# A change to a kernel

A Trainium2 kernel in raw Bass. Each change is traced through the code before it is run; then its result is given, and at the end why.

## The kernel

This version passes the check below. Parts that the changes do not touch are left out, as marked.

~~~python
from contextlib import ExitStack
import concourse.bass as bass
from concourse import mybir
P = 128
F32 = mybir.dt.float32
F32R = mybir.dt.float32r
F16 = mybir.dt.float16
U8 = mybir.dt.uint8
ALU = mybir.AluOpType
ACT = mybir.ActivationFunctionType
AX_X = mybir.AxisListType.X
QMAX = 127.0
HALF_BIAS = 1536.0
ROUND = 1.5 * 2.0 ** 23 + 0x6600
TINY = 1.2e-38
def adaln_ffn(nc, x, cond, fside, conv_w, cond_w, ffn0_w, w0, b0, w1, b1, w2, b2, mix_w, mix_b,
              ffn1_w, ffn1_scale, out):
    B, C, L = x.shape
    D = cond.shape[1]
    _, CG, TAPS = conv_w.shape
    G = C // CG
    NK = w2.shape[1]
    NB = P // C
    NT = B // NB
    LC = L // P
    PAD = TAPS // 2
    SH = 2
    MS = (TAPS + 1) // SH
    CH = C // 2
    GH = G // 2
    NR = P // (CH * SH)
    HL = L // SH
    XW = L + 2 * PAD
# ... lines 34 to 43 stand in the diff
    with ExitStack() as ctx:
        def sb(name, shape, dt=F32):
            return ctx.enter_context(nc.sbuf_tensor(name, shape, dt))
        def sem(name):
            return ctx.enter_context(nc.semaphore(name))
        ident = sb("ident", [P, P])
        ident_h = sb("ident_h", [P, P], F16)
# ... lines 51 to 63 stand in the diff
        bias_col = sb("bias_col", [P, 2, NT])
        cond_raw = sb("cond_raw", [B, D])
        cond_w_raw = sb("cond_w_raw", [C, D])
        cond_T = sb("cond_T", [D, B])
        cond_wT = sb("cond_wT", [D, C, SH])
        q_raw = sb("q_raw", [P, LC, L])
        q_round = sb("q_round", [P, LC, L])
        q_max = sb("q_max", [P, 3, LC])
# ... lines 72 to 78 stand in the diff
        w0_sb = sb("w0_sb", [D, P])
        w1_sb = sb("w1_sb", [P, P])
        w2_sb = sb("w2_sb", [P, NK])
        b0_col = sb("b0_col", [P, 1])
        b1_col = sb("b1_col", [P, 1])
        b2_rows = sb("b2_rows", [B, NK])
        mixk = sb("mixk", [NK, C, C])
        mixb = sb("mixb", [NK, C])
        hid = sb("hid", [P, 2, B])
        att = sb("att", [B, 3, NK])
        att_s = sb("att_s", [B, 4])
        att_T = sb("att_T", [NK, B])
        aggb = sb("aggb", [B, 2, C], F32R)
# ... lines 92 to 98 stand in the diff
        row_both = sb("row_both", [P, 2, 2, 2])
        c_scale = sb("c_scale", [P, 2, 2, 2])
        c_inv = sb("c_inv", [P, 2, 2, 2])
        n_scale = sb("n_scale", [P, 2, 2, 2])
        n_high = sb("n_high", [P, 2, 2])
        a_scale = sb("a_scale", [P, NT])
        rounded = sb("rounded", [P, 4, 2, HL])
        xq = sb("xq", [P, 2, 4 * P], F16)
        xr = sb("xr", [P, 4, L])
        delta = sb("delta", [P, 2, L], F16)
        x1 = sb("x1", [P, NX1, L])
        z = sb("z", [P, 2, L])
        z_hi = sb("z_hi", [P, NH, L], F32R)
# ... lines 112 to 124 stand in the diff
        q_in = [sem(f"q_in{a}") for a in range(LC)]
        sign_in = sem("sign_in"); scale_in = sem("scale_in")
        w0_in = sem("w0_in"); b0_in = sem("b0_in"); w1_in = sem("w1_in"); b1_in = sem("b1_in")
        w2_in = sem("w2_in"); b2_in = sem("b2_in"); mixk_in = sem("mixk_in"); mixb_in = sem("mixb_in")
        cond_turned = sem("cond_turned"); cond_copied = sem("cond_copied")
        spread_ready = sem("spread_ready"); conv_turned = sem("conv_turned"); conv_copied = sem("conv_copied")
        ctx_ready = sem("ctx_ready"); fside_copied = sem("fside_copied"); bias_copied = sem("bias_copied")
        h_mm = sem("h_mm"); h_ready = sem("h_ready")
        logits_mm = sem("logits_mm"); soft_step = sem("soft_step"); exp_ready = sem("exp_ready")
        att_ready = sem("att_ready"); att_turned = sem("att_turned"); att_copied = sem("att_copied")
        aggb_mm = sem("aggb_mm"); aggb_hi = sem("aggb_hi"); aggb_lo = sem("aggb_lo"); aggb_rows = sem("aggb_rows")
# ... lines 136 to 146 stand in the diff
        xq_ready = sem("xq_ready"); ffn0_done = sem("ffn0_done"); delta_ready = sem("delta_ready")
        x1_ready = sem("x1_ready"); mix_done = sem("mix_done"); z_ready = sem("z_ready")
        hi_ready = sem("hi_ready"); lo_ready = sem("lo_ready"); ffn1_done = sem("ffn1_done")
        res_ready = sem("res_ready")
        def need(eng, s, value):
# ... lines 152 to 158 stand in the diff
            return FIN[C * ol:C * (ol + 1), :].rearrange("p (o t b) -> p b t o", o=OH, b=NB)[:, b]
        block = ctx.enter_context(nc.Block())
# ... lines 161 to 171 stand in the diff
            def store(t):
                sp.wait_ge(res_ready, t + 1)
                sp.dma_start(out_rows[P * t:P * (t + 1), :], res[:, t % 4, :]).then_inc(stored[t % 4], 16)
            sp.wait_ge(pad_zeroed, 1)
            sp.dma_start(conv_pad[:, :, 1:1 + TAPS], conv_w).then_inc(conv_in, 16)
# ... lines 177 to 206 stand in the diff
        def _(pe):
            def warm(n):
# ... lines 209 to 215 stand in the diff
                pe.wait_ge(h_ready, 1)
                pe.wait_ge(w1_in, 16)
                pe.matmul(SMALL[:, B:2 * B], w1_sb[:], hid[:, 0, :], start=True, stop=True).then_inc(h_mm, 1)
            def logits():
                pe.wait_ge(h_ready, 2)
                pe.wait_ge(w2_in, 16)
                pe.matmul(SMALL[0:B, 2 * B:2 * B + NK], hid[:, 1, :], w2_sb[:], start=True, stop=True)\
                  .then_inc(logits_mm, 1)
            def ffn0_weights(a):
                pe.wait_ge(q_rounded, a + 1)
                need(pe, wq_ready, a - 1)
                for ih in range(2):
                    for p in range(2):
                        first = 4 * P * ih + 2 * p
                        mm = pe.transpose(QTURN[a % 2].bitcast(F16)[:, P * (2 * ih + p):P * (2 * ih + p + 1)],
# ... lines 231 to 239 stand in the diff
                pe.transpose(SMALL[0:NK, 3 * B:4 * B], att[:, 2, :], ident[0:B, 0:B]).then_inc(att_turned, 1)
            def mixing_weights():
                pe.wait_ge(att_copied, 1)
# ... lines 243 to 249 stand in the diff
                                   start=True, stop=True)
                mm.then_inc(agg_mm, 1)
            def spread_bias(n, last_turn):
                pe.wait_ge(aggb_rows, 32)
# ... lines 254 to 282 stand in the diff
                if t in (4, 5, 6):
                    pe.wait_ge(bc_copied, t - 2)
                for g in range(2):
                    for ih in range(2):
                        first = 2 * P * ih
                        turned = TURN[:, 2 * P * ih:2 * P * (ih + 1)].rearrange("i (p j g o) -> i g p j o", p=SH, j=NB, g=2)
                        mm = pe.matmul(turned[:, g], rounded[:, t % 4, g, :].bitcast(F16)[:, first:first + 2 * P:2],
                                       ident_p[:], start=True, stop=True)
                mm.then_inc(turn_done, 1)
            def ffn0_tile(t):
                pe.wait_ge(xq_ready, t + 1)
                need(pe, delta_ready, t)
                for c in range(LC):
                    mm = pe.matmul(ACC, xq[:, t % 2, P * c:P * (c + 1)], wq[:, c, :], start=(c == 0), stop=(c == LC - 1))
                mm.then_inc(ffn0_done, 1)
            def mix_tile(t):
                pe.wait_ge(x1_ready, t + 1)
                need(pe, z_ready, t)
                for c in range(LC):
                    mm = pe.matmul(Z[:, P * c:P * (c + 1)], x1[:, t % NX1, P * c:P * (c + 1)], mix[:, t, :],
                                   start=True, stop=True)
                mm.then_inc(mix_done, 1)
            def ffn1_tile(t):
                pe.wait_ge(hi_ready, t + 1)
                need(pe, res_ready, t)
                for c in range(LC):
                    pe.matmul(FIN, z_hi[:, t % NH, P * c:P * (c + 1)], sign[:, c, :], start=(c == 0), stop=False)
                pe.wait_ge(lo_ready, t + 1)
                for c in range(LC):
                    mm = pe.matmul(FIN, z_lo[:, t % NH, P * c:P * (c + 1)], sign[:, c, :], start=False,
                                   stop=(c == LC - 1))
# ... lines 314 to 374 stand in the diff
                    ffn1_tile(t - 5)
                if t in (5, 6, 7):
                    spread_bias(t - 4, t - 2)
                if 2 <= t - 2 < NT:
                    ffn0_tile(t - 2)
                if 1 <= t - 3 < NT:
                    mix_tile(t - 3)
# ... lines 382 to 424 stand in the diff
            def softmax_first():
                dve.wait_ge(logits_mm, 1)
                dve.wait_ge(b2_in, 16)
                dve.tensor_tensor(att[:, 0, :], SMALL[0:B, 2 * B:2 * B + NK], b2_rows[:], ALU.add).then_inc(soft_step, 1)
                dve.wait_ge(soft_step, 1)
                dve.tensor_reduce(att_s[:, 0:1], att[:, 0, :], AX_X, ALU.max).then_inc(soft_step, 1)
                dve.wait_ge(soft_step, 2)
                dve.tensor_scalar(att_s[:, 1:2], att_s[:, 0:1], -1.0, None, ALU.mult).then_inc(soft_step, 1)
            def softmax_second():
                dve.wait_ge(exp_ready, 1)
                dve.reciprocal(att_s[:, 3:4], att_s[:, 2:3]).then_inc(soft_step, 1)
                dve.wait_ge(soft_step, 4)
                dve.tensor_scalar(att[:, 2, :], att[:, 1, :], att_s[:, 3:4], None, ALU.mult).then_inc(att_ready, 1)
            def attention_copy():
                dve.wait_ge(att_turned, 1)
                dve.tensor_copy(att_T[:], SMALL[0:NK, 3 * B:4 * B]).then_inc(att_copied, 1)
            def mixed_bias():
# ... lines 442 to 444 left out
                dve.tensor_tensor(aggb[:, 1, :], SMALL[0:B, 4 * B:4 * B + C], aggb[:, 0, :].bitcast(F32), ALU.subtract)\
                   .then_inc(aggb_lo, 1)
            def mixing_weights():
                dve.wait_ge(mix_zeroed, 1)
                dve.wait_ge(agg_mm, 1)
                for b in range(NB):
                    last = dve.tensor_copy(mix_block(b, OL - 1), agg_block(b, OL - 1))
# ... lines 452 to 458 stand in the diff
            def scales(t, n):
                q, hs = t // 2 % 2, slice(t % 2, t % 2 + n)
                flat = lambda a: a[:, q, hs, :].rearrange("r h g -> r (h g)")
                done = t + n
                dve.wait_ge(max_done, done)
                dve.stream_shuffle(flat(row_swap), flat(row_max), [i ^ 1 for i in range(32)]).then_inc(swap_done, n)
                dve.wait_ge(swap_done, done)
                dve.scalar_tensor_tensor(out=flat(row_both), in0=flat(row_max), scalar=QMAX * TINY, in1=flat(row_swap),
                                         op0=ALU.max, op1=ALU.max).then_inc(both_done, n)
                dve.wait_ge(both_done, done)
                dve.tensor_scalar(flat(c_scale), flat(row_both), 1.0 / QMAX, None, ALU.mult).then_inc(cscale_done, n)
                dve.wait_ge(cscale_done, done)
                dve.reciprocal(flat(c_inv), flat(c_scale)).then_inc(cinv_done, n)
                dve.stream_shuffle(flat(n_scale), flat(c_scale), [2 * (i % 16) for i in range(32)]).then_inc(nscale_done, n)
                dve.wait_ge(nscale_done, done)
                dve.tensor_scalar(n_high[:, q, hs], n_scale[:, q, hs, 1], low_high[:, 1:2], None, ALU.mult)\
                   .then_inc(nhigh_done, n)
# ... lines 476 to 489 stand in the diff
                need(dve, x1_ready, t - 1)
                dve.scalar_tensor_tensor(out=delta[:, t % 2, :], in0=ACC, scalar=a_scale[:, t:t + 1],
                                         in1=w_scale[:], op0=ALU.mult, op1=ALU.mult).then_inc(delta_ready, 1)
            def mix_bias(t):
                dve.wait_ge(mix_done, t + 1)
                dve.wait_ge(bc_copied, t // 4 + 1)
                need(dve, hi_ready, t - 1)
                need(dve, lo_ready, t - 1)
                dve.tensor_tensor(z[:, t % 2, :].rearrange("p (c r) -> p c r", c=LC),
                                  Z.rearrange("p (c r) -> p c r", c=LC),
                                  aggb_bc[:, t:t + 1, :].to_broadcast([P, LC, P]), ALU.add).then_inc(z_ready, 1)
            def result(t):
                dve.wait_ge(ffn1_done, t + 1)
                need(dve, stored[t % 4], 16 * (t // 4))
# ... lines 504 to 571 stand in the diff
                act.activation(hid[:, n, :], SMALL[:, B * n:B * (n + 1)], ACT.Gelu, bias=bias).then_inc(h_ready, 1)
            def ffn0_weights(a):
                act.wait_ge(q_turned, a + 1)
                act.activation(wq[:, :, P * a:P * (a + 1)],
                               QTURN[a % 2].bitcast(F16)[:, 0:L].rearrange("p (c f) -> p c f", c=LC),
                               ACT.Identity, bias=half_col[:, 0:1]).then_inc(wq_ready, 1)
            def exponentials():
                act.wait_ge(soft_step, 3)
                act.activation(att[:, 1, :], att[:, 0, :], ACT.Exp, bias=att_s[:, 1:2],
                               accum_out=att_s[:, 2:3]).then_inc(exp_ready, 1)
            def mixing_weights():
                act.wait_ge(mix_zeroed, 1)
                act.wait_ge(agg_mm, 1)
                for ol in range(OL - 1):
                    for b in range(NB):
                        last = act.activation(mix_block(b, ol), agg_block(b, ol), ACT.Copy)
                last.then_inc(agg_copied, 1)
            def spread_bias(n):
# ... lines 590 to 603 stand in the diff
                act.activation(xq[:, t % 2, :], TURN, ACT.Identity, bias=half_col[:, 0:1])\
                   .then_inc(xq_ready, 1)
            def high_part(t):
# ... lines 607 to 640 stand in the diff
            pool.wait_ge(ident_part, 1)
            nc.gpsimd.affine_select(out=ident[:], in_=ident[:], compare_op=ALU.not_equal, fill=1.0, base=0,
                                    pattern=[[-1, P]], channel_multiplier=1).then_inc(ident_ready, 1)
            nc.gpsimd.memset(group_mask[:], 1.0).then_inc(mask_part, 1)
            pool.wait_ge(mask_part, 1)
            nc.gpsimd.affine_select(out=group_mask[:], in_=group_mask[:], compare_op=ALU.is_ge, fill=0.0, base=0,
                                    pattern=[[-CG, G]], channel_multiplier=1).then_inc(mask_part, 1)
            pool.wait_ge(mask_part, 2)
# ... lines 649 to 660 stand in the diff
              .then_inc(ident_h_ready, 1)
            nc.gpsimd.memset(row_mask[:], 1.0).then_inc(rowm_part, 1)
            pool.wait_ge(rowm_part, 1)
            nc.gpsimd.affine_select(out=row_mask[:], in_=row_mask[:], compare_op=ALU.is_ge, fill=0.0, base=0,
                                    pattern=[[-CH, 2 * NR]], channel_multiplier=1).then_inc(rowm_part, 1)
# ... lines 666 to 678 stand in the diff
                need(pool, res_ready, t - NX1 + 1)
                nc.gpsimd.tensor_tensor(x1[:, t % NX1, :], xr[:, t % 4, :], delta[:, t % 2, :], ALU.add)\
                  .then_inc(x1_ready, 1)
            def low_part(t):
                pool.wait_ge(hi_ready, t + 1)
# ... lines 684 to 697 stand in the diff
def kernel(**inputs):
    import numpy as _np
# ... lines 700 to 716 left out
~~~

## The check

Each version is built for the chip and then run in the instruction-level simulator with its race detector on. The run must end, and the outputs must be finite and agree with the reference within bounds. A version can fail by a data race, a semaphore race, a deadlock, NaN or inf, wrong values, a read of memory that it has not written, or a refusal by the build. The simulator fills memory that was never written with NaN and refuses most reads of bytes that still belong to an earlier tile.

## Change 1, to the kernel above

~~~diff
--- before.py
+++ after.py
@@ -34,10 +34,10 @@
     OL = P // C
     OH = C // OL
     NQ = B * C // 512
-    NX = 3
+    NX = 2
     NX1 = 6
     NH = 3
-    WARM = (9, 3, 3)
+    WARM = (7, 3)
     assert D == P and CH * SH == C and NR == 4 and MS * SH == TAPS + 1 and NT == 16 and NQ == 4
     x_rows = x.rearrange("b c l -> (b c) l")
     out_rows = out.rearrange("b c l -> (b c) l")
@@ -51,13 +51,14 @@
         ones = sb("ones", [P, P])
         ones_r = sb("ones_r", [2, P], F32R)
         half_col = sb("half_col", [P, 1])
+        table_col = sb("table_col", [P, 2])
         group_mask = sb("group_mask", [C, G])
-        in_half = sb("in_half", [C, GH])
+        fold = sb("fold", [C, CH])
         row_mask = sb("row_mask", [P, 2 * NR])
         low_high = sb("low_high", [P, 2])
         ident_p = sb("ident_p", [P, P], F16)
         conv_pad = sb("conv_pad", [C, CG, TAPS + 3])
-        conv_spread = sb("conv_spread", [C, SH, MS, GH, CG, SH])
+        conv_spread = sb("conv_spread", [C, SH, MS, G, CG, SH])
         conv_st = sb("conv_st", [P, MS, CH, SH])
         fside_row = sb("fside_row", [1, C])
         fside_rep = sb("fside_rep", [1, C, SH])
@@ -72,7 +73,6 @@
         q_inv = sb("q_inv", [P, LC])
         wq = sb("wq", [P, LC, L], F16)
         w_scale = sb("w_scale", [P, L])
-        w_diag = sb("w_diag", [P, LC, P])
         sign_raw = sb("sign_raw", [P, LC, L], U8)
         sign = sb("sign", [P, LC, L], F32R)
         scale_col = sb("scale_col", [P, 1])
@@ -92,7 +92,7 @@
         aggb_row = sb("aggb_row", [2, B * C], F32R)
         aggb_bc = sb("aggb_bc", [P, NT, P])
         mix = sb("mix", [P, NT, P])
-        xs = sb("xs", [P, NX, NB, XW])
+        xs = sb("xs", [P, NX, 2, NB, XW])
         ysb = sb("ysb", [P, 4, 2, HL])
         row_max = sb("row_max", [P, 2, 2, 2])
         row_swap = sb("row_swap", [P, 2, 2, 2])
@@ -112,13 +112,13 @@
         z_lo = sb("z_lo", [P, NH, L], F32R)
         res = sb("res", [P, 4, L])
         ps = ctx.enter_context(nc.psum_tensor("ps", [P, 8, 512], F32))
-        Y = [ps[:, r, 0:HL] for r in range(NR)]
+        Y = [ps[:, r, :] for r in range(NR)]
         TURN, ACC, Z, FIN = ps[:, 4, :], ps[:, 5, :], ps[:, 6, :], ps[:, 7, :]
         SMALL = Z
-        QTURN = [ACC, FIN]
+        QTURN = [ACC, TURN]
         warm_set = sem("warm_set"); pads_set = sem("pads_set"); consts_set = sem("consts_set")
         ident_part = sem("ident_part"); ident_ready = sem("ident_ready"); ident_h_ready = sem("ident_h_ready")
-        mask_part = sem("mask_part"); mask_ready = sem("mask_ready"); half_ready = sem("half_ready")
+        mask_part = sem("mask_part"); mask_ready = sem("mask_ready"); fold_ready = sem("fold_ready"); gelu_table = sem("gelu_table")
         rowm_part = sem("rowm_part"); rowm_ready = sem("rowm_ready"); low_high_ready = sem("low_high_ready")
         mix_zeroed = sem("mix_zeroed"); sign_ready = sem("sign_ready"); pad_zeroed = sem("pad_zeroed")
         cond_in = sem("cond_in"); cond_w_in = sem("cond_w_in"); conv_in = sem("conv_in"); fside_in = sem("fside_in")
@@ -136,11 +136,11 @@
         agg_mm = sem("agg_mm"); agg_copied = sem("agg_copied"); bc_mm = sem("bc_mm"); bc_copied = sem("bc_copied")
         q_maxima = sem("q_maxima"); q_scales = sem("q_scales"); q_floored = sem("q_floored")
         q_inverted = sem("q_inverted"); q_rounded = sem("q_rounded"); q_turned = sem("q_turned")
-        wq_ready = sem("wq_ready"); diag_ready = sem("diag_ready"); wsc_mm = sem("wsc_mm"); wsc_ready = sem("wsc_ready")
-        x_in = [[sem(f"x_in{s}{h}") for h in range(2)] for s in range(NX)]
+        wq_ready = sem("wq_ready"); wsc_mm = sem("wsc_mm"); wsc_ready = sem("wsc_ready")
+        x_in = [[sem(f"x_in{s}{q}") for q in range(2)] for s in range(NX)]
         xr_in = [sem(f"xr_in{s}") for s in range(4)]
         stored = [sem(f"stored{s}") for s in range(4)]
-        conv_done = sem("conv_done"); y_ready = sem("y_ready"); max_done = sem("max_done")
+        pair_done = sem("pair_done"); conv_done = sem("conv_done"); y_ready = sem("y_ready"); max_done = sem("max_done")
         swap_done = sem("swap_done"); both_done = sem("both_done"); cscale_done = sem("cscale_done")
         cinv_done = sem("cinv_done"); nscale_done = sem("nscale_done"); nhigh_done = sem("nhigh_done")
         ascale_done = sem("ascale_done"); quant_done = sem("quant_done"); turn_done = sem("turn_done")
@@ -152,7 +152,7 @@
             if value > 0:
                 eng.wait_ge(s, value)
         def slot(t):
-            return (t // 2) % NX
+            return t // 4 % NX
         def mix_block(b, ol):
             return mix[C * b:C * (b + 1), :, C * b + ol:C * (b + 1):OL]
         def agg_block(b, ol):
@@ -161,11 +161,11 @@
         @block.sync
         def _(sp):
             def load_x(t):
-                need(sp, conv_done, t - 2 * NX + 1)
-                h = t % 2
+                need(sp, conv_done, t // 4 - NX + 2)
+                q, h = t // 2 % 2, t % 2
                 for s in range(SH):
-                    sp.dma_start(xs[64 * h + s:64 * (h + 1):SH, slot(t), :, PAD - s:PAD - s + L],
-                                 x[NB * t:NB * (t + 1)].rearrange("b c l -> c b l")).then_inc(x_in[slot(t)][h], 16)
+                    sp.dma_start(xs[64 * h + s:64 * (h + 1):SH, slot(t), q, :, PAD - s:PAD - s + L],
+                                 x[NB * t:NB * (t + 1)].rearrange("b c l -> c b l")).then_inc(x_in[slot(t)][q], 16)
             def load_rows(t):
                 need(sp, x1_ready, t - 3)
                 sp.dma_start(xr[:, t % 4, :], x_rows[P * t:P * (t + 1), :]).then_inc(xr_in[t % 4], 16)
@@ -177,30 +177,27 @@
             sp.wait_ge(pads_set, 2)
             load_x(0)
             load_x(1)
-            sp.dma_start(mixk[:], mix_w).then_inc(mixk_in, 16)
-            sp.dma_start(mixb[:], mix_b).then_inc(mixb_in, 16)
+            for a in range(LC):
+                sp.dma_start(q_raw[:, a, :], ffn0_w[P * a:P * (a + 1), :]).then_inc(q_in[a], 16)
+            load_x(2)
+            load_x(3)
             load_rows(0)
             sp.dma_start(sign_raw[:], ffn1_w.rearrange("(a p) f -> p a f", p=P)).then_inc(sign_in, 16)
-            load_x(2)
-            load_x(3)
-            sp.dma_start(scale_col[:], ffn1_scale.partition_broadcast(P)).then_inc(scale_in, 16)
             load_rows(1)
             load_x(4)
             load_x(5)
+            load_x(6)
+            load_x(7)
             load_rows(2)
             load_rows(3)
-            sp.wait_ge(aggb_lo, 1)
-            for h in range(2):
-                sp.dma_start(aggb_row[h:h + 1, :].bitcast(F32).rearrange("a (b o) -> a b o", b=B),
-                             aggb[:, h, :].bitcast(F32)).then_inc(aggb_rows, 16)
-            for t in range(2, NT + 6):
-                if t % 2 == 0 and t + 4 < NT:
+            sp.dma_start(scale_col[:], ffn1_scale.partition_broadcast(P)).then_inc(scale_in, 16)
+            for t in range(4, NT + 5):
+                if t + 4 < NT:
                     load_x(t + 4)
-                    load_x(t + 5)
-                if 4 <= t + 1 < NT:
-                    load_rows(t + 1)
-                if 0 <= t - 6 < NT:
-                    store(t - 6)
+                if t < NT:
+                    load_rows(t)
+                if 0 <= t - 5 < NT:
+                    store(t - 5)
             for s in range(4):
                 sp.wait_ge(stored[s], 16 * (NT // 4))
         @block.tensor
@@ -209,7 +206,6 @@
                 for _ in range(n):
                     pe.matmul(ACC[:, 0:P], ones[:], ones[:], start=True, stop=True)
             def hidden1():
-                pe.wait_ge(bias_copied, 1)
                 pe.wait_ge(w0_in, 16)
                 pe.matmul(SMALL[:, 0:B], w0_sb[:], cond_T[:, 0:B], start=True, stop=True).then_inc(h_mm, 1)
             def hidden2():
@@ -231,9 +227,10 @@
                                           q_round[:, a, :].bitcast(F16)[:, first:first + 4 * P - 3:4], ident_h[:])
                 mm.then_inc(q_turned, 1)
             def ffn0_scales():
-                pe.wait_ge(diag_ready, LC)
+                pe.wait_ge(wq_ready, LC)
                 for a in range(LC):
-                    mm = pe.matmul(TURN[:, P * a:P * (a + 1)], ones[:], w_diag[:, a, :], start=True, stop=True)
+                    mm = pe.matmul(TURN[:, P * a:P * (a + 1)], q_max[:, 1, a:a + 1].to_broadcast([P, P]), ident[:],
+                                   start=True, stop=True)
                 mm.then_inc(wsc_mm, 1)
             def attention():
                 pe.wait_ge(att_ready, 1)
@@ -243,7 +240,6 @@
                 pe.wait_ge(mixk_in, 16)
                 pe.wait_ge(mixb_in, 16)
                 pe.matmul(SMALL[0:B, 4 * B:4 * B + C], att_T[:], mixb[:], start=True, stop=True).then_inc(aggb_mm, 1)
-                pe.wait_ge(wq_ready, LC)
                 for h in range(OH):
                     mm = pe.matmul(FIN[:, B * h:B * (h + 1)],
                                    mixk[:, OL * h:OL * (h + 1), :].rearrange("k o c -> k (o c)"), att_T[:],
@@ -254,29 +250,23 @@
                 pe.wait_ge(consts_set, 2)
                 need(pe, xq_ready, last_turn + 1)
                 pe.matmul(TURN, ones_r[:], aggb_row[:, 512 * n:512 * (n + 1)], start=True, stop=True).then_inc(bc_mm, 1)
-            def conv_inputs(t):
-                pe.wait_ge(x_in[slot(t)][t % 2], 32 * (t // (2 * NX) + 1))
-                need(pe, y_ready, t - 1)
-            def conv_step(t, m):
-                h = t % 2
-                for r in (2 * h, 2 * h + 1):
+            def conv_inputs(n, qs):
+                for q in qs:
+                    pe.wait_ge(x_in[n % NX][q], 64 * (n // NX + 1))
+                need(pe, y_ready, 2 * (4 * n + 2 * qs[0]))
+            def conv_step(n, qs, m):
+                for r in range(NR):
                     for j in range(NB):
-                        mm = pe.matmul(Y[r][C * j:C * (j + 1), :],
+                        mm = pe.matmul(Y[r][C * j:C * (j + 1), HL * qs[0]:HL * (qs[-1] + 1)],
                                        conv_st[C * r:C * (r + 1), m].rearrange("k o p -> k (o p)"),
-                                       xs[C * r:C * (r + 1), slot(t), j, SH * m:SH * m + L - 1:SH],
+                                       xs[C * r:C * (r + 1), n % NX, qs[0]:qs[-1] + 1, j, SH * m:SH * m + L - 1:SH],
                                        start=(m == 0), stop=(m == MS - 1), tile_position=(C * r, C * j))
-                if m == MS - 1:
-                    mm.then_inc(conv_done, 1)
-            def conv_tile(t):
-                conv_inputs(t)
+                return mm
+            def conv(n, qs):
+                conv_inputs(n, qs)
                 for m in range(MS):
-                    conv_step(t, m)
-            def conv_pair(t):
-                conv_inputs(t)
-                conv_inputs(t + 1)
-                for m in range(MS):
-                    conv_step(t, m)
-                    conv_step(t + 1, m)
+                    mm = conv_step(n, qs, m)
+                mm.then_inc(pair_done if n == 0 else conv_done, 1)
             def turn_tile(t):
                 pe.wait_ge(quant_done, t + 1)
                 need(pe, xq_ready, t)
@@ -314,61 +304,66 @@
                 mm.then_inc(ffn1_done, 1)
             pe.wait_ge(warm_set, 1)
             warm(WARM[0])
+            pe.wait_ge(fold_ready, 1)
+            pe.wait_ge(spread_ready, SH * SH)
+            for p in range(SH):
+                for m in range(MS):
+                    for h in range(2):
+                        at = CH * (MS * p + m)
+                        mm = pe.matmul(FIN[64 * h:64 * (h + 1), at:at + CH],
+                                       conv_spread[:, p, m].rearrange("o g c s -> o (g c s)"), fold[:],
+                                       start=True, stop=True, tile_position=(0, 64 * h))
+            mm.then_inc(conv_turned, 1)
             pe.wait_ge(ident_ready, 1)
             pe.wait_ge(cond_in, 16)
             pe.wait_ge(cond_w_in, 16)
             pe.transpose(TURN[:, 0:B], cond_raw[:], ident[0:B, 0:B])
             pe.transpose(TURN[:, B:B + C], cond_w_raw[:], ident[0:C, 0:C]).then_inc(cond_turned, 1)
-            pe.wait_ge(spread_ready, SH * GH)
-            for p in range(SH):
-                for m in range(MS):
-                    mm = pe.transpose(FIN[0:C, C * (MS * p + m):C * (MS * p + m + 1)],
-                                      conv_spread[:, p, m].rearrange("o g c s -> o (g c s)"), ident[0:C, 0:C])
-            mm.then_inc(conv_turned, 1)
             warm(WARM[1])
             pe.wait_ge(cond_copied, 2)
+            hidden1()
             pe.wait_ge(fside_copied, 1)
             for g in range(2):
                 for j in range(NB):
-                    pe.matmul(SMALL[C * j:C * (j + 1), NT * g:NT * (g + 1)],
+                    pe.matmul(FIN[C * j:C * (j + 1), 256 + NT * g:256 + NT * (g + 1)],
                               cond_wT[:, CH * g:CH * (g + 1)].rearrange("d o p -> d (o p)"),
                               cond_T[:, j:B:NB], start=True, stop=False, tile_position=(0, C * j))
                 for j in range(NB):
-                    mm = pe.matmul(SMALL[C * j:C * (j + 1), NT * g:NT * (g + 1)],
+                    mm = pe.matmul(FIN[C * j:C * (j + 1), 256 + NT * g:256 + NT * (g + 1)],
                                    fside_rep[:, CH * g:CH * (g + 1)].rearrange("a o p -> a (o p)"),
                                    ones[0:1, 0:NT], start=False, stop=True, tile_position=(0, C * j))
             mm.then_inc(ctx_ready, 1)
-            warm(WARM[2])
-            pe.wait_ge(conv_copied, 2)
-            conv_tile(0)
-            hidden1()
             hidden2()
+            conv_inputs(0, [0])
+            pe.wait_ge(conv_copied, 1)
+            for m in range(MS):
+                mm = conv_step(0, [0], m)
+                if m == 1:
+                    logits()
+            mm.then_inc(pair_done, 1)
+            attention()
             pe.wait_ge(ident_h_ready, 2)
             ffn0_weights(0)
-            logits()
             ffn0_weights(1)
+            pe.wait_ge(bias_copied, 1)
+            mixing_weights()
             ffn0_weights(2)
             ffn0_weights(3)
-            pe.wait_ge(conv_copied, 3)
-            conv_tile(1)
+            conv(0, [1])
             ffn0_scales()
-            attention()
             pe.wait_ge(wsc_ready, 1)
             turn_tile(0)
-            mixing_weights()
             ffn0_tile(0)
-            conv_pair(2)
             turn_tile(1)
-            pe.wait_ge(aggb_lo, 1)
+            spread_bias(0, 1)
             ffn0_tile(1)
-            spread_bias(0, 1)
             pe.wait_ge(agg_copied, 2)
             mix_tile(0)
             pe.wait_ge(bc_copied, 1)
             pe.wait_ge(sign_ready, 1)
             for t in range(4, NT + 5):
-                if t % 2 == 0 and t < NT:
-                    conv_pair(t)
+                if t % 4 == 0 and t < NT:
+                    conv(t // 4, [0, 1])
                 if 2 <= t - 2 < NT:
                     turn_tile(t - 2)
                 if 0 <= t - 5:
@@ -382,43 +377,41 @@
         @block.vector
         def _(dve):
             dve.memset(conv_pad[:], 0.0).then_inc(pad_zeroed, 1)
-            dve.memset(xs[:, :, :, 0:PAD], 0.0).then_inc(pads_set, 1)
-            dve.memset(xs[:, :, :, PAD + L - 1:XW], 0.0).then_inc(pads_set, 1)
+            dve.memset(xs[:].rearrange("p n q b w -> p (n q b) w")[:, :, 0:PAD], 0.0).then_inc(pads_set, 1)
+            dve.memset(xs[:].rearrange("p n q b w -> p (n q b) w")[:, :, PAD + L - 1:XW], 0.0).then_inc(pads_set, 1)
             dve.memset(ones[:], 1.0).then_inc(warm_set, 1)
             dve.memset(ones_r[:].bitcast(F32), 1.0).then_inc(consts_set, 1)
             dve.memset(half_col[:], -HALF_BIAS).then_inc(consts_set, 1)
             def conv_weights():
+                dve.wait_ge(ident_ready, 1)
+                dve.tensor_tensor(fold[:], ident[0:C, 0:CH], ident[0:C, CH:C], ALU.add).then_inc(fold_ready, 1)
                 dve.wait_ge(mask_ready, 1)
-                dve.tensor_tensor(in_half[:], group_mask[:, 0:GH], group_mask[:, GH:G], ALU.add).then_inc(half_ready, 1)
-                dve.wait_ge(half_ready, 1)
                 dve.wait_ge(conv_in, 16)
+                own = group_mask[:].unsqueeze(1).unsqueeze(3).to_broadcast([C, MS, G, CG])
                 for p in range(SH):
-                    taps = conv_pad[:, :, 1 - p:1 - p + SH * MS].rearrange("o c (m s) -> o m c s", s=SH)
-                    for g in range(GH):
-                        dve.tensor_scalar(conv_spread[:, p, :, g], taps, in_half[:, g:g + 1], None, ALU.mult)\
+                    for s in range(SH):
+                        taps = conv_pad[:, :, 1 - p + s:1 - p + s + SH * MS - 1:SH].rearrange("o c m -> o m c")
+                        dve.tensor_tensor(conv_spread[:, p, :, :, :, s],
+                                          taps.unsqueeze(2).to_broadcast([C, MS, G, CG]), own, ALU.mult)\
                            .then_inc(spread_ready, 1)
-            def conv_copy(g):
-                dve.tensor_copy(conv_st[C * g:C * (g + 1)],
-                                FIN[0:C, 0:SH * MS * C]
-                                .rearrange("k (p m o) -> k m o p", p=SH, m=MS)[:, :, CH * g:CH * (g + 1)])\
+            def conv_copy():
+                dve.wait_ge(conv_turned, 1)
+                dve.tensor_copy(conv_st[:], FIN[:, 0:SH * MS * CH].rearrange("k (p m o) -> k m o p", p=SH, m=MS))\
                    .then_inc(conv_copied, 1)
             def conv_bias():
                 dve.wait_ge(ctx_ready, 1)
-                dve.tensor_copy(bias_col[:], SMALL[:, 0:2 * NT].rearrange("r (g t) -> r g t", g=2)).then_inc(bias_copied, 1)
-            def ffn0_maxima():
-                for a in range(LC):
-                    dve.wait_ge(q_in[a], 16)
-                    dve.tensor_reduce(q_max[:, 0, a:a + 1], q_raw[:, a, :], AX_X, ALU.max, apply_absolute_value=True)\
-                       .then_inc(q_maxima, 1)
-                dve.wait_ge(q_maxima, LC)
-                dve.tensor_scalar(q_max[:, 2, :], q_max[:, 0, :], 1.0 / QMAX, TINY, ALU.mult, ALU.max).then_inc(q_floored, 1)
-                dve.tensor_scalar(q_max[:, 1, :], q_max[:, 0, :], 1.0 / QMAX, None, ALU.mult).then_inc(q_scales, 1)
-                dve.wait_ge(q_floored, 1)
-                dve.reciprocal(q_inv[:], q_max[:, 2, :]).then_inc(q_inverted, 1)
-                dve.wait_ge(q_inverted, 1)
-            def ffn0_round(a):
-                dve.tensor_scalar(q_round[:, a, :], q_raw[:, a, :], q_inv[:, a:a + 1], ROUND, ALU.mult, ALU.add)\
-                   .then_inc(q_rounded, 1)
+                dve.tensor_copy(bias_col[:], FIN[:, 256:256 + 2 * NT].rearrange("r (g t) -> r g t", g=2)).then_inc(bias_copied, 1)
+            def ffn0_maximum(a):
+                dve.wait_ge(q_in[a], 16)
+                dve.tensor_reduce(q_max[:, 0, a:a + 1], q_raw[:, a, :], AX_X, ALU.max, apply_absolute_value=True)\
+                   .then_inc(q_maxima, 1)
+            def ffn0_inverses(h):
+                a = slice(2 * h, 2 * h + 2)
+                dve.wait_ge(q_maxima, 2 * h + 2)
+                dve.tensor_scalar(q_max[:, 2, a], q_max[:, 0, a], 1.0 / QMAX, TINY, ALU.mult, ALU.max).then_inc(q_floored, 1)
+                dve.tensor_scalar(q_max[:, 1, a], q_max[:, 0, a], 1.0 / QMAX, None, ALU.mult).then_inc(q_scales, 1)
+                dve.wait_ge(q_floored, h + 1)
+                dve.reciprocal(q_inv[:, a], q_max[:, 2, a]).then_inc(q_inverted, 1)
             def ffn0_scales():
                 dve.wait_ge(wsc_mm, 1)
                 dve.tensor_copy(w_scale[:], TURN).then_inc(wsc_ready, 1)
@@ -452,7 +445,7 @@
                 last.then_inc(agg_copied, 1)
             def maxima(t):
                 q, h = t // 2 % 2, t % 2
-                dve.wait_ge(y_ready, t + 1)
+                dve.wait_ge(y_ready, 2 * t + 2)
                 need(dve, quant_done, t - 3)
                 dve.tensor_reduce(row_max[:, q, h, :], ysb[:, t % 4], AX_X, ALU.max, apply_absolute_value=True)\
                    .then_inc(max_done, 1)
@@ -476,14 +469,6 @@
                 dve.wait_ge(nhigh_done, done)
                 dve.scalar_tensor_tensor(out=a_scale[:, t:t + n], in0=n_scale[:, q, hs, 0], scalar=low_high[:, 0:1],
                                          in1=n_high[:, q, hs], op0=ALU.mult, op1=ALU.add).then_inc(ascale_done, n)
-            def quantise(t):
-                q, h = t // 2 % 2, t % 2
-                dve.wait_ge(cinv_done, t + 1)
-                need(dve, turn_done, t - 3)
-                for g in range(2):
-                    last = dve.tensor_scalar(rounded[:, t % 4, g, :], ysb[:, t % 4, g, :], c_inv[:, q, h, g:g + 1], ROUND,
-                                             ALU.mult, ALU.add)
-                last.then_inc(quant_done, 1)
             def dequantise(t):
                 dve.wait_ge(ffn0_done, t + 1)
                 dve.wait_ge(ascale_done, t + 1)
@@ -504,68 +489,63 @@
                 dve.scalar_tensor_tensor(out=res[:, t % 4, :], in0=FIN, scalar=scale_col[:, 0:1],
                                          in1=x1[:, t % NX1, :], op0=ALU.mult, op1=ALU.add).then_inc(res_ready, 1)
             conv_weights()
+            conv_copy()
             dve.wait_ge(cond_turned, 1)
             dve.tensor_copy(cond_T[:], TURN[:, 0:B]).then_inc(cond_copied, 1)
             dve.tensor_copy(cond_wT[:], TURN[:, B:B + C].unsqueeze(2).to_broadcast([D, C, SH])).then_inc(cond_copied, 1)
             dve.wait_ge(fside_in, 16)
             dve.tensor_copy(fside_rep[:], fside_row[:].unsqueeze(2).to_broadcast([1, C, SH])).then_inc(fside_copied, 1)
-            dve.wait_ge(conv_turned, 1)
-            conv_copy(0)
-            conv_copy(1)
             conv_bias()
+            ffn0_maximum(0)
+            ffn0_maximum(1)
+            ffn0_inverses(0)
+            softmax_first()
+            ffn0_maximum(2)
+            softmax_second()
+            ffn0_maximum(3)
+            ffn0_inverses(1)
+            attention_copy()
             dve.wait_ge(rowm_ready, 1)
             dve.tensor_reduce(low_high[:], row_mask[:].rearrange("r (k h) -> r h k", h=2), AX_X, ALU.add)\
                .then_inc(low_high_ready, 1)
-            ffn0_maxima()
-            ffn0_round(0)
-            softmax_first()
-            for a in range(1, LC):
-                ffn0_round(a)
             dve.wait_ge(low_high_ready, 1)
             maxima(0)
-            scales(0, 1)
-            quantise(0)
-            softmax_second()
-            ffn0_scales()
-            attention_copy()
             maxima(1)
-            scales(1, 1)
-            quantise(1)
+            scales(0, 2)
             mixed_bias()
             mixing_weights()
-            dequantise(0)
+            ffn0_scales()
             maxima(2)
             maxima(3)
             scales(2, 2)
+            dequantise(0)
             dequantise(1)
-            quantise(2)
-            quantise(3)
             dve.wait_ge(scale_in, 16)
-            mix_bias(0)
             for t in range(4, NT + 5):
+                if 0 <= t - 4 < NT:
+                    mix_bias(t - 4)
                 if t % 2 == 0 and t < NT:
                     maxima(t)
+                if t % 4 == 2 and t < NT:
+                    maxima(t + 1)
+                if t % 2 == 1 and t < NT:
+                    scales(t - 1, 2)
                 if t - 5 >= 0:
                     result(t - 5)
-                if t % 2 == 0 and t < NT:
+                if t % 4 == 0 and t < NT:
                     maxima(t + 1)
-                    scales(t, 2)
                 if 2 <= t - 2 < NT:
                     dequantise(t - 2)
-                if t < NT:
-                    quantise(t)
-                if 1 <= t - 3 < NT:
-                    mix_bias(t - 3)
         @block.scalar
         def _(act):
             act.dma_start(cond_raw[:], cond).then_inc(cond_in, 16)
             act.dma_start(cond_w_raw[:], cond_w).then_inc(cond_w_in, 16)
-            for a in range(LC):
-                act.dma_start(q_raw[:, a, :], ffn0_w[P * a:P * (a + 1), :]).then_inc(q_in[a], 16)
+            act.dma_start(w0_sb[:], w0).then_inc(w0_in, 16)
+            act.dma_start(b0_col[:], b0.rearrange("(c a) -> c a", a=1)).then_inc(b0_in, 16)
+            act.dma_start(w1_sb[:], w1).then_inc(w1_in, 16)
+            act.dma_start(b1_col[:], b1.rearrange("(c a) -> c a", a=1)).then_inc(b1_in, 16)
             act.wait_ge(consts_set, 2)
-            def conv_repeat():
-                act.wait_ge(conv_copied, 2)
-                act.activation(conv_st[2 * C:4 * C], conv_st[0:2 * C], ACT.Copy).then_inc(conv_copied, 1)
+            act.activation(table_col[:, 0:1], half_col[:], ACT.Gelu).then_inc(gelu_table, 1)
             def hidden(n, bias_in, bias):
                 act.wait_ge(h_mm, n + 1)
                 act.wait_ge(bias_in, 16)
@@ -590,14 +570,15 @@
                 act.wait_ge(bc_mm, n + 1)
                 act.activation(aggb_bc[:, 4 * n:4 * (n + 1), :].rearrange("p t r -> p (t r)"), TURN, ACT.Copy)\
                    .then_inc(bc_copied, 1)
-            def convolved(t):
-                act.wait_ge(conv_done, t + 1)
+            def convolved(t, g):
+                if t < 4:
+                    act.wait_ge(pair_done, t // 2 + 1)
+                else:
+                    act.wait_ge(conv_done, t // 4)
                 act.wait_ge(bias_copied, 1)
                 need(act, quant_done, t - 3)
-                for g in range(2):
-                    last = act.activation(ysb[:, t % 4, g, :], Y[2 * (t % 2) + g], ACT.Identity,
-                                          bias=bias_col[:, g, t:t + 1])
-                last.then_inc(y_ready, 1)
+                act.activation(ysb[:, t % 4, g, :], Y[2 * (t % 2) + g][:, HL * (t // 2 % 2):HL * (t // 2 % 2 + 1)],
+                               ACT.Identity, bias=bias_col[:, g, t:t + 1]).then_inc(y_ready, 1)
             def quantised(t):
                 act.wait_ge(turn_done, t + 1)
                 need(act, ffn0_done, t - 1)
@@ -607,34 +588,48 @@
                 act.wait_ge(z_ready, t + 1)
                 need(act, ffn1_done, t - NH + 1)
                 act.activation(z_hi[:, t % NH, :], z[:, t % 2, :], ACT.Copy).then_inc(hi_ready, 1)
-            conv_repeat()
-            convolved(0)
             hidden(0, b0_in, b0_col[:, 0:1])
             hidden(1, b1_in, b1_col[:, 0:1])
+            exponentials()
+            convolved(0, 0)
+            convolved(0, 1)
+            convolved(1, 0)
+            convolved(1, 1)
             ffn0_weights(0)
-            exponentials()
             ffn0_weights(1)
             ffn0_weights(2)
             ffn0_weights(3)
-            convolved(1)
+            mixing_weights()
+            act.wait_ge(aggb_lo, 1)
+            for h in range(2):
+                act.dma_start(aggb_row[h:h + 1, :].bitcast(F32).rearrange("a (b o) -> a b o", b=B),
+                              aggb[:, h, :].bitcast(F32)).then_inc(aggb_rows, 16)
+            convolved(2, 0)
+            convolved(2, 1)
             quantised(0)
-            mixing_weights()
-            convolved(2)
+            convolved(3, 0)
+            convolved(3, 1)
             quantised(1)
-            convolved(3)
             spread_bias(0)
-            high_part(0)
             for t in range(4, NT + 5):
-                if t % 2 == 0 and t < NT:
-                    convolved(t)
+                if t % 4 == 0:
+                    if 0 <= t - 4 < NT:
+                        high_part(t - 4)
+                    if t < NT:
+                        convolved(t, 0)
                 if 2 <= t - 2 < NT:
                     quantised(t - 2)
-                if t % 2 == 0 and t < NT:
-                    convolved(t + 1)
+                if t % 4 != 0 and 0 <= t - 4 < NT:
+                    high_part(t - 4)
                 if t in (5, 6, 7):
                     spread_bias(t - 4)
-                if 1 <= t - 3 < NT:
-                    high_part(t - 3)
+                if t % 4 == 0 and t < NT:
+                    convolved(t, 1)
+                    convolved(t + 1, 0)
+                    convolved(t + 1, 1)
+                if t % 4 in (1, 2) and t < NT:
+                    convolved(t + 1, 0)
+                    convolved(t + 1, 1)
         @block.gpsimd
         def _(pool):
             nc.gpsimd.memset(ident[:], 0.0).then_inc(ident_part, 1)
@@ -649,12 +644,10 @@
             nc.gpsimd.affine_select(out=group_mask[:], in_=group_mask[:], compare_op=ALU.is_ge, fill=0.0,
                                     base=CG - 1, pattern=[[CG, G]], channel_multiplier=-1).then_inc(mask_ready, 1)
             pool.dma_start(fside_row[:], fside.rearrange("(a c) -> a c", a=1)).then_inc(fside_in, 16)
-            pool.dma_start(w0_sb[:], w0).then_inc(w0_in, 16)
-            pool.dma_start(b0_col[:], b0.rearrange("(c a) -> c a", a=1)).then_inc(b0_in, 16)
-            pool.dma_start(w1_sb[:], w1).then_inc(w1_in, 16)
-            pool.dma_start(b1_col[:], b1.rearrange("(c a) -> c a", a=1)).then_inc(b1_in, 16)
             pool.dma_start(w2_sb[:], w2).then_inc(w2_in, 16)
             pool.dma_start(b2_rows[:], b2.partition_broadcast(B)).then_inc(b2_in, 16)
+            pool.dma_start(mixk[:], mix_w).then_inc(mixk_in, 16)
+            pool.dma_start(mixb[:], mix_b).then_inc(mixb_in, 16)
             pool.wait_ge(ident_ready, 1)
             nc.gpsimd.tensor_copy(ident_h[:], ident[:]).then_inc(ident_h_ready, 1)
             nc.gpsimd.tensor_copy(ident_p[:].rearrange("k (p o) -> k p o", p=SH), ident[:].rearrange("k (o p) -> k p o", p=SH))\
@@ -666,13 +659,20 @@
             pool.wait_ge(rowm_part, 2)
             nc.gpsimd.affine_select(out=row_mask[:], in_=row_mask[:], compare_op=ALU.is_ge, fill=0.0,
                                     base=CH - 1, pattern=[[CH, 2 * NR]], channel_multiplier=-1).then_inc(rowm_ready, 1)
-            pool.wait_ge(q_scales, 1)
+            nc.gpsimd.memset(mix[:], 0.0).then_inc(mix_zeroed, 1)
             for a in range(LC):
-                nc.gpsimd.tensor_scalar(w_diag[:, a, :], ident[:], q_max[:, 1, a:a + 1], None, ALU.mult)\
-                  .then_inc(diag_ready, 1)
-            nc.gpsimd.memset(mix[:], 0.0).then_inc(mix_zeroed, 1)
-            pool.wait_ge(sign_in, 16)
-            nc.gpsimd.tensor_scalar(sign[:], sign_raw[:], 2.0, -1.0, ALU.mult, ALU.add).then_inc(sign_ready, 1)
+                pool.wait_ge(q_inverted, a // 2 + 1)
+                nc.gpsimd.tensor_scalar(q_round[:, a, :], q_raw[:, a, :], q_inv[:, a:a + 1], ROUND, ALU.mult, ALU.add)\
+                  .then_inc(q_rounded, 1)
+            def quantise(t):
+                q, h = t // 2 % 2, t % 2
+                pool.wait_ge(cinv_done, t + 1)
+                pool.wait_ge(y_ready, 2 * t + 2)
+                need(pool, turn_done, t - 3)
+                for g in range(2):
+                    last = nc.gpsimd.tensor_scalar(rounded[:, t % 4, g, :], ysb[:, t % 4, g, :], c_inv[:, q, h, g:g + 1], ROUND,
+                                                   ALU.mult, ALU.add)
+                last.then_inc(quant_done, 1)
             def first_sum(t):
                 pool.wait_ge(delta_ready, t + 1)
                 pool.wait_ge(xr_in[t % 4], 16 * (t // 4 + 1))
@@ -684,14 +684,22 @@
                 need(pool, ffn1_done, t - NH + 1)
                 nc.gpsimd.tensor_tensor(z_lo[:, t % NH, :], z[:, t % 2, :], z_hi[:, t % NH, :].bitcast(F32), ALU.subtract)\
                   .then_inc(lo_ready, 1)
+            quantise(0)
+            quantise(1)
+            pool.wait_ge(sign_in, 16)
+            nc.gpsimd.tensor_scalar(sign[:], sign_raw[:], 2.0, -1.0, ALU.mult, ALU.add).then_inc(sign_ready, 1)
+            quantise(2)
+            quantise(3)
             first_sum(0)
             first_sum(1)
-            low_part(0)
             for t in range(4, NT + 5):
+                if 0 <= t - 4 < NT:
+                    low_part(t - 4)
+                if t % 2 == 1 and t < NT:
+                    quantise(t - 1)
+                    quantise(t)
                 if 2 <= t - 2 < NT:
                     first_sum(t - 2)
-                if 1 <= t - 3 < NT:
-                    low_part(t - 3)
 _INS = ['x', 'cond_128', 'fside_S_0', 'L0_cond_weight', 'L0_cond_c_weight', 'L0_ffn_weight', 'L1_cond_W0',
         'L1_cond_b0', 'L1_cond_W1', 'L1_cond_b1', 'L1_cond_W2', 'L1_cond_b2', 'L1_cond_weight',
         'L1_cond_bias_k', 'L1_ffn_kernel', 'L1_ffn_scale']
~~~

### Trace

1. Hunks in order.
- Constants: NX 3→2, WARM has two entries.
- SBUF: `table_col`, `fold` [C,CH] new; `conv_spread` uses G; `w_diag` gone; `xs` gains a q dim.
- PSUM: `Y[r]` is the whole bank r; `QTURN = [ACC, TURN]` (banks 5, 4).
- Semaphores: `fold_ready`, `gelu_table`, `pair_done` new; `diag_ready`, `half_ready` gone; `x_in[s][q]`.
- SP: `load_x` per four-tile slot; q_raw loads move here; aggb_row DMAs move to ACT.
- PE: `hidden1` drops `bias_copied`; `ffn0_scales` waits on `wq_ready` and broadcasts `q_max`; `mixing_weights` drops `wq_ready`; conv over (n, qs); fold matmuls into FIN; context bias into FIN[:,256:288]; new order.
- DVE: fold, spread, one `conv_copy`, split maxima; `quantise` and q rounding move to Pool; new order.
- ACT: w0..b1 DMAs, dummy Gelu, `convolved(t,g)`; new order.
- Pool: mixk/mixb DMAs, rounding, `quantise`.

2. Shapes. C = 2·CH and NR = 128/C = 4 give C=32, CH=16, NB=4, B=64, OL=4, OH=8. ACC is 512 wide, so L=512, LC=4, HL=256. TAPS is not printed; the old `FIN[0:C, 0:SH*MS*C]` bounds MS ≤ 8, so the new SH·MS·CH ≤ 256 stays below column 256.

3. `x_in`. Each `load_x` gives 2×16; tiles with h=0,1 share `x_in[slot][q]`, so 64 per use; PE waits `64*(n//NX+1)`, the full count. Slot reuse: t=8 waits `conv_done >= 2-2+2 = 2`. `conv_done` counts n=1,2,3 as 1,2,3. Slot 0 needs only n=0 finished, so 2 looks high: `conv_done` reaches 2 after conv(2), and conv(2) reads tiles 8..11. Recomputed: `t // 4 - NX + 2` at t=8 is 2 − 2 + 2 = 2. The figure stands.

4. Following that count. PE `conv` ends with `mm.then_inc(pair_done if n == 0 else conv_done, 1)`. Calls: n=0 q=0 (inline, `pair_done`=1), `conv(0,[1])` (`pair_done`=2), then the loop `if t % 4 == 0 and t < NT: conv(t // 4, [0, 1])` at t=4, 8, 12. So `conv_done`=1 after n=1, 2 after n=2, 3 after n=3. ACT agrees with this numbering: `act.wait_ge(conv_done, t // 4)` gives 1 for tiles 4..7. No other printed line increments `conv_done`.

5. Early loads: t=0..3 need 0−2+2 = 0, skipped by `need`. t=4..7 need 1−2+2 = 1. So `load_x(4)`, issued in the SP preamble, starts with `sp.wait_ge(conv_done, 1)`. That value arrives only when conv(1,[0,1]) completes. conv(1) begins with `conv_inputs(1,[0,1])`: `pe.wait_ge(x_in[1 % 2][0], 64 * (1 // 2 + 1))` = `x_in[1][0] >= 64`. The only increments of `x_in[1][0]` are from `load_x` with slot(t)=1, q=0: t=4,5 (and 12,13). `slot(4) = 4 // 4 % 2 = 1`, q = 4//2%2 = 0. SP therefore waits for conv(1), and conv(1) waits for SP's `load_x(4)`. The cycle is closed and independent of timing. The old line, `t - 2*NX + 1`, was ≤0 for t≤5 and 1 at t=6, met by tile 0; the new constant does not match the `pair_done`/`conv_done` split. Python precedence gives (t//4) − NX + 2, with no other reading.

6. What runs before the stall matters for ranking. SP issues conv_pad, `load_x(0..1)`, q_raw, `load_x(2..3)`, `load_rows(0)`, sign_raw, `load_rows(1)`, then blocks. The other engines can run their preambles up to tile 3, so an earlier race there would come first.

7. FIN (bank 7). Fold matmuls write columns below 256; DVE `conv_copy` waits `conv_turned`. Context matmuls write FIN[:,256:288] after `cond_copied >= 2`, which DVE increments after `conv_copy` in its queue; DVE is strict FIFO, and `conv_copy` read is followed by the two copies whose completion PE awaits. PE `mixing_weights` overwrites FIN[:,0:512] after `pe.wait_ge(bias_copied, 1)`. `ffn1_tile(0)` follows `agg_copied >= 2`. Accumulation: `start=True` per j clears only that quadrant; g=1 starts after g=0's group has stopped. Closed.

8. Fold matmul: lhsT is [32, G·CG·SH = 64], rhs `fold` [32,16], output 64 partitions at 64h. All of `conv_spread` is written over (p,s), 4 increments against `SH*SH`. The slice end `1-p+s+SH*MS-1` is at most TAPS+2 within TAPS+3. `fold` reads `ident` after `ident_ready`.

9. TURN as QTURN[1]. `ffn0_weights(1)` writes TURN after `cond_copied >= 2`, already awaited. a=3 has `need(pe, wq_ready, 2)`. `ffn0_scales` waits `wq_ready >= 4`; `turn_tile(0)` follows `wsc_ready`. `spread_bias(0,1)` needs `xq_ready >= 2`. ACC: `ffn0_tile(0)` comes after `wq_ready >= 4`.

10. `q_max[:,1,a]` read by PE with no wait on `q_scales`. The chain is: DVE writes it (`q_scales`), then `reciprocal` (`q_inverted`), Pool (`q_rounded`), PE, ACT (`wq_ready`). The reciprocal waits only on `q_floored`, so ordering rests on DVE's FIFO: a later DVE instruction has completed before PE reads. If the detector does not carry in-queue completion across, this is flagged as a race, before the stall. The Trainium skill does not say how the detector treats it. The zero-step stationary operand `to_broadcast([P, P])` is also new; its legality for the build is not stated.

11. SMALL (bank 6). `hidden1` writes [0:64] after `cond_copied`; `hidden2` waits `h_ready >= 1`; `logits` waits `h_ready >= 2`; `attention` waits `att_ready`, downstream of `softmax_first`; `mixing_weights` waits `att_copied`; `mix_tile(0)` follows `aggb_rows` through `spread_bias(0,1)`, and ACT issues those DMAs after `aggb_lo`. Every pair is chained.

12. Y banks. `conv(0,[1])` needs `y_ready >= 2*(0+2) = 4`, all four ACT reads of tiles 0,1. Its `start=True` clears bits only. conv(1) needs `y_ready >= 8`. Row tiles r write different banks. ACT reads tiles 2,3 after `pair_done >= 2`.

13. Preamble cycles. ACT `convolved(0,0)` needs `pair_done` 1, which comes before PE `attention`; DVE `softmax_second` needs `exponentials`, which precedes it. ACT `ffn0_weights(0..3)` need PE turns; PE `mixing_weights` between a=1 and 2 needs `att_copied`, available once q_in[3] lands. PE `ffn0_scales` needs `wq_ready` 4; DVE `ffn0_scales` follows `scales(0,2)`; Pool `quantise(0)` needs `cinv_done`. ACT `mixing_weights` needs `agg_mm`, given earlier. `table_col` is written after `consts_set >= 2` and never read. No second cycle appears before t=4.

14. Pool `quantise` uses SBUF operands only, with fp32 pointer scalars; `c_inv` reuse is chained by `need(dve, quant_done, t-3)` in `maxima`.

15. Weighing. The cycle of step 5 is certain on every schedule: SP stops at `load_x(4)` on `conv_done >= 1`, PE stops in `conv_inputs(1, …)` on `x_in[1][0] >= 64`. A build refusal of the broadcast operand or a flagged race on `q_max[:,1]` (step 10) would come earlier but is only possible. The run is expected to end in deadlock.

Verdict before the run: it deadlocks (chance of passing: 2 in 100).

### Result

The version deadlocked.

~~~text
DeadlockException: Deadlock detected!
simulate(): machine quiescent with 7 timeline(s) still parked — deadlock:
  Core 0: SP waits for PE, PE waits for SP.
  Core 0: SP is stuck at I-71 (DMACopy, kernel.py:167): conv_done (Sem180) is 0 and must be >= 1. PE I-559 (Matmult, kernel.py:260) would add 1, but comes 80 instructions after I-479, where PE is stuck; 2 more instructions would add to it.
  Core 0: PE is stuck at I-479 (EventSemaphore, just before kernel.py:260): x_in10 (Sem169) is 0 and must be >= 64. SP I-71 (DMACopy, kernel.py:167) would add 16, but SP is stuck at it; 7 more instructions would add to it.
  Core 0: PL is stuck at I-1897 (TensorTensor, kernel.py:685): hi_ready (Sem198) is 0 and must be >= 1. ACT I-1650 (Activation, kernel.py:590) would add 1, but ACT is stuck at it; 15 more instructions would add to it.
  Core 0: DVE is stuck at I-1287 (EventSemaphore, just before kernel.py:483): scale_in (Sem125) is 0 and must be >= 16. SP I-84 (DMACopy, kernel.py:193) would add 16, but comes 10 instructions after I-71, where SP is stuck.
  Core 0: ACT is stuck at I-1650 (Activation, kernel.py:590): z_ready (Sem197) is 0 and must be >= 1. DVE I-1288 (TensorTensor, kernel.py:483) would add 1, but comes 1 instruction after I-1287, where DVE is stuck; 15 more instructions would add to it.
~~~

## Trying a fix

Step 5 found it: SP at I-71 needs `conv_done` 1 in `load_x(4)`, while PE at I-479 needs `x_in10` 64. `conv_done` skips n=0, so `t // 4 - NX + 2` is one too high. The repair must admit t=4..7 and still guard reuse.

~~~diff
--- before.py
+++ after.py
@@ -162,5 +162,5 @@
         def _(sp):
             def load_x(t):
-                need(sp, conv_done, t // 4 - NX + 2)
+                need(sp, conv_done, t // 4 - NX + 1)
                 q, h = t // 2 % 2, t % 2
                 for s in range(SH):
~~~

The count becomes 0 for t=4..7, 1 for t=8..11 and 2 for t=12..15. PE queue order puts conv(0) before `conv_done` 1 and conv(1) before 2, so both slots are guarded. conv(1) and conv(2) need only loads issued earlier on SP. The steady loop runs for the first time, so a hidden race or value fault remains possible, but its waits for `y_ready`, `quant_done`, `xr_in` and `stored` show no second cycle. Chance of passing: 86 in 100.

The patched version passed the check.

The run confirms that the wait cycle is gone and that no race or value fault lay behind it in this check; the patched version was not run on a chip. The patch cures the fault but orders more than needed. Tiles 8..11 wait for conv(1) although slot 0 needs only `pair_done >= 2`, and tiles 12..15 wait for conv(2) although conv(1) suffices. So the phrase "one too high" in the try holds only against the cycle: reuse itself needs `t // 4 - NX`, which is two lower than the failing count, with `pair_done >= 2` standing for conv(0).

## Why change 1 failed

The rule comes from the code: a load into a slot must wait for the convolution that read the slot's previous tiles; it may wait for a later one, but never for one that needs the load itself. Because n=0 counts on `pair_done`, `conv_done` equals n after conv(n), and `t // 4 - NX + 2` with NX = 2 names conv(t // 4) in each group from t=4 on. Before the change, the per-tile wait `t - 2 * NX + 1` named the earlier tile in the same place. The cycle lies in explicit semaphore waits, so a chip would hang too (not run).

The trace in hindsight. Step 5 decided it. Step 3 had already met the same fault of the code one group later, and wrongly let it pass: at t=8 the wait for 2 names conv(2), which reads tiles 8..11, and its remark that 2 looks high was right.

Step 5's remark on the old line also holds: at t=6 the wait is 1 on `conv_done`, and tile 0 supplies it.

Step 10's doubts are settled for the checker: the broadcast stationary operand built, and the patched version keeps the `q_max[:, 1]` read with no wait on `q_scales` and no race was flagged. Neither settles the chip.

To carry over. When a change moves some increments to a new semaphore or regroups tiles per slot, recompute each slot-reuse wait for every group of loads, the first ones included. Confirm that the awaited value comes no earlier than the end of the slot's previous reads, and that nothing it depends on needs that load.
